# A change to a kernel

A Trainium2 kernel in raw Bass. Each change is traced through the code before it is run; then its result is given, and at the end why.

## The inputs

From the reference program:

~~~python
kernel_name = 'mk_seq_preln_d2_jaxref_r8_3e2ecb'
~~~

The reference program's inputs, by name, type and shape:

~~~text
L0_attn_inputs: float32 [4, 512, 128]
L0_attn_A: float32 [128]
L0_attn_BC: float32 [128, 128]
L0_ffn_wqkv: float32 [2, 128, 1536]
L0_ffn_q_scale: float32 [2, 64]
L0_ffn_k_scale: float32 [2, 64]
L0_ffn_wo: float32 [2, 512, 128]
L0_ffn_ln_g: float32 [2, 128]
L0_ffn_ln_b: float32 [2, 128]
L0_ffn_w1: float32 [2, 128, 682]
L0_ffn_b1: float32 [2, 682]
L0_ffn_w2: float32 [2, 341, 128]
L0_ffn_b2: float32 [2, 128]
L1_attn_Wq: float32 [128, 128]
L1_attn_bq: float32 [128]
L1_attn_Wk: float32 [128, 128]
L1_attn_bk: float32 [128]
L1_attn_Wv: float32 [128, 1024]
L1_attn_bv: float32 [1024]
L1_attn_gamma: float32 [128]
L1_attn_beta: float32 [128]
L1_ffn_gate_w: float32 [128, 32]
L1_ffn_shared_gate_w: float32 [128, 256]
L1_ffn_shared_up_w: float32 [128, 256]
L1_ffn_shared_down_w: float32 [256, 128]
L1_ffn_routed_gate_w: float32 [32, 128, 256]
L1_ffn_routed_up_w: float32 [32, 128, 256]
L1_ffn_routed_down_w: float32 [32, 256, 128]
~~~

## The kernel

This version passes the check below. Parts that the changes do not touch are left out, as marked.

~~~python
import concourse.bass as bass
from concourse import mybir
from contextlib import ExitStack
FP = mybir.dt.float32
BF = mybir.dt.bfloat16
I32 = mybir.dt.int32
U32 = mybir.dt.uint32
ALU = mybir.AluOpType
ACT = mybir.ActivationFunctionType
AX = mybir.AxisListType
P = 128
BATCH, SEQ = 4, 512
TOK = BATCH * SEQ
NT = SEQ // P
# ... lines 15 to 17 left out
BANK = 512
LAYERS, HEADS, DH, WIN = 2, 8, 64, 64
# ... lines 20 to 27 left out
VG = P // GRP
# ... lines 29 to 35 left out
SLOT_TILES = TILES + EXP - 1
AHEAD = 4
LOOP_TILES = -(-SLOT_TILES // AHEAD) * AHEAD
PASSES = LOOP_TILES // AHEAD
UP, XT, BACK, NUM = 2, 3, 1, 2
SLOT_ROWS = (LOOP_TILES + AHEAD) * P
ROW = P + 1
NEG = -1e30
def head_at(j):
    return 2 * (j % HP) + j // HP
def after(it, per_pair, n):
    return it * per_pair + max(n, 0) + 1
COUNTED = {
# ... lines 49 to 56 stand in the diff
    with ExitStack() as ctx:
        def sb(name, shape, dt=FP):
            return ctx.enter_context(nc.sbuf_tensor(name, shape, dt))
        def sem(name):
            return ctx.enter_context(nc.semaphore(name))
        region_a = sb("region_a", [P, EXP * 2 * INTER])
        region_d = sb("region_d", [P, EXP * IC * P + 88])
        region_b = sb("region_b", [P, 10400])
        region_r = sb("region_r", [P, 2 * 4096])
        used = {}
        def part(region, width, dt=FP):
            at = used.get(region.name, 0)
            used[region.name] = at + width
            assert used[region.name] <= region.shape[1], (region.name, used[region.name])
            return region[:, at:at + width]
        KZW = WIN + SEQ
# ... lines 73 to 75 left out
        hnT = [part(region_a, SEQ), sq[:, 0:SEQ]]
        ZEROS = 4 * ROW
        zeros = part(region_a, ZEROS)
        wqkv = [part(region_d, 3 * INNER) for _ in range(LAYERS)]
        wo = [part(region_d, 4 * P).rearrange("p (c n) -> p c n", c=4) for _ in range(LAYERS)]
        w1 = [part(region_d, 2 * HC * HW).rearrange("p (g c n) -> p g c n", g=2, c=HC) for _ in range(LAYERS)]
        w2 = [part(region_d, HC * P).rearrange("p (c n) -> p c n", c=HC) for _ in range(LAYERS)]
        tab_c, tab_s = (part(region_d, LAYERS * NT * 2 * DH).rearrange("p (l t z d) -> p l t z d", l=LAYERS, t=NT, z=2)
                        for _ in range(2))
        qT = [part(region_b, HP * SEQ).rearrange("p (h t) -> p h t", h=HP) for _ in range(2)]
# ... lines 86 to 88 left out
        qn = [region_r[:, (HEADS_LAG + i) * 2 * INNER:(HEADS_LAG + 1 + i) * 2 * INNER] for i in range(2)]
        o_sb = [region_r[:, s * 4096:s * 4096 + 2048].rearrange("p (t n) -> p t n", t=NT) for s in range(2)]
        act = [region_r[0:HW, s * 4096 + 2048:s * 4096 + 3584].rearrange("p (c t) -> p c t", c=HC) for s in range(2)]
        hs = [region_r[:, s * 4096 + 3584:(s + 1) * 4096].rearrange("p (t n) -> p t n", t=NT) for s in range(2)]
        xr = sb("xr", [P, TILES, P])
        y = [sb(f"y{s}", [P, NT, P]) for s in range(2)]
        hT = [sb(f"hT{s}", [P, SEQ]) for s in range(2)]
        pts = [sb(f"pts{i}", [P, HEADS, P]) for i in range(2)]
        hT_scan = [pts[s][:, 0:4, :].rearrange("p h q -> p (h q)") for s in range(2)]
        rot_b = sb("rot_b", [P, 2 * INNER])
        rotb = [rot_b[:, :], region_r[:, 5 * 2 * INNER:6 * 2 * INNER]]
        oT = [sb(f"oT{i}", [P, 4, P]) for i in range(2)]
        ybase = rot_b[:, 0:SEQ].rearrange("p (t c) -> p t c", t=NT)
# ... lines 102 to 107 stand in the diff
        ln_gb = sb("ln_gb", [P, LAYERS, 2])
        b1 = sb("b1", [HW, LAYERS, 2, HC])
        b2 = sb("b2", [P, LAYERS, P])
        stats = [sb(f"stats{i}", [P, NT, 6]) for i in range(2)]
        mv = [sb(f"mv{i}", [P, NT, 2]) for i in range(2)]
        rstd = [sb(f"rstd{i}", [P, NT]) for i in range(2)]
        ssum = sb("ssum", [P, 2 * HEADS])
        ssum_c = sb("ssum_c", [P, 2 * HEADS])
        var_eps = [sb(f"var_eps{i}", [P, NT]) for i in range(2)]
        eps = sb("eps", [P, NT])
        neg_half = sb("neg_half", [P, 2 * HEADS])
        rnorm = sb("rnorm", [P, 2 * HEADS])
        length = part(region_a, 2 * HEADS)
        root = part(region_a, 2 * HEADS)
        newton = part(region_a, 2 * HEADS)
        warm = part(region_a, 1)
        smx = [sb(f"smx{i}", [P, HEADS]) for i in range(2)]
        orec = [sb(f"orec{i}", [P, 2, 4]) for i in range(2)]
        V1_AT = 28 * 2 * INTER
        def stack(region, at):
            return region[:, at:at + H1 * SEQ // 2].bitcast(BF).rearrange("p (h t) -> p h t", h=H1)
        half_st = H1 * SEQ // 2
# ... lines 130 to 143 left out
        ones_f = sb("ones_f", [P, EXP])
        sel = sb("sel", [P, 2, 2 * (VG + 1)])
        ones_row = hT[1][0:NSH, 320:320 + P // 2].bitcast(BF)
        gate_w = hT[1][:, 384:384 + EXP]
        gb1 = sb("gb1", [P, 2])
        bqk = sb("bqk", [P, 2])
        mneg = [sb(f"mneg{i}", [P, H1 * NT]) for i in range(2)]
        shift_r = hT[1][0:H1 * NT, 0:P]
        shift_p = hT[1][0:H1 * NT, P:P + NSH * P // 2].bitcast(BF).rearrange("p (r t) -> p r t", r=NSH)
        arec = sb("arec", [P, 2, 16])
        def part_of(z, r):
            return qk_parts[z][:, 2 - r if z else r, :]
        parts_dram = nc.dram_tensor("parts_dram", (2, 3, P, SEQ), BF).ap()
# ... lines 157 to 185 left out
        exp_of = region_b[0:1, 8864:8864 + LOOP_TILES + AHEAD].bitcast(I32)
        xs_dram = nc.dram_tensor("xs_dram", (SLOT_ROWS, ROW), FP).ap()
        y_dram = nc.dram_tensor("y_dram", (AHEAD + TOK, P), FP).ap()
        base_c = region_r[:, 0:NT * 2 * DH].rearrange("p (t z d) -> p t z d", t=NT, z=2)
        base_s = region_r[:, 512:1024].rearrange("p (t z d) -> p t z d", t=NT, z=2)
        scales = region_r[:, 1024:1024 + LAYERS * 4 * DH].rearrange("p (l c z d) -> p l c z d", l=LAYERS, c=2, z=2)
        mask_f = region_r[:, 2048:2048 + 2 * P].rearrange("p (m k) -> p m k", m=2)
        ps = ctx.enter_context(nc.psum_tensor("ps", [P, 8 * BANK], FP))
        def bank(n, width=BANK, of=1):
            return ps[:, n * BANK:n * BANK + width * of]
        S = {n: sem(n) for n in (
            "x_in", "small_in", "warm", "ones_f", "w_in", "tabs", "idn", "zero_p",
            "ln_turn", "norm_turn", "v_turn", "ln_stats", "ln_mv", "ln_eps", "ln_rstd", "ln_out",
# ... lines 199 to 208 stand in the diff
        st_in = [sem(f"l1_st_in{i}") for i in range(3)]
        sh_in = [sem(f"l1_sh_in{i}") for i in range(3)]
        M = {n: sem("moe_" + n) for n in (
            "zeros", "zeroed", "w_gu", "w_d", "w_in", "w_gate", "lg_used", "tri", "hT_mm", "hT_sb", "logits", "step", "rmax", "esc", "hot", "ranked",
            "rank_mm", "slots", "scaled", "up_mm", "silu", "acted", "down_mm", "x4s", "scattered",
            "sp_turn", "pool_turn", "ids", "xT_mm", "xT_sb", "gu_mm", "r_silu", "r_act", "actT_mm", "actT_sb", "y_mm", "y_sb", "x4")}
        xs_in = [sem(f"moe_xs_in{i}") for i in range(AHEAD)]
        gathered = [sem(f"moe_gathered{i}") for i in range(BATCH)]
        ys_out = [sem(f"moe_ys_out{i}") for i in range(AHEAD)]
        block = ctx.enter_context(nc.Block())
        def experts(engine, step):
            for r in range(AHEAD):
                step(0, r, False)
# ... lines 222 to 267 left out
        def unit(l, s):
            return 2 * l + s
        def ut(l, s, t):
            return 4 * unit(l, s) + t
        UT = 2 * NT
        NU, NUT = 2 * LAYERS, UT * LAYERS
        NLN = 2 + 2 * LAYERS
# ... lines 275 to 283 left out
        def _(sp):
# ... lines 285 to 287 left out
            for dst, src in loads:
                sp.dma_start(dst, src).then_inc(S["small_in"], 16)
            sp.dma_start(scales, A["scales"].partition_broadcast(P)).then_inc(S["small_in"], 16)
            sp.dma_start(b2[:, :, :], A["b2"].partition_broadcast(P)).then_inc(S["small_in"], 16)
            for l in range(LAYERS):
                sp.dma_start(wqkv[l], A["wqkv"][l, :, :]).then_inc(S["w_in"], 16)
                sp.dma_start(wo[l], A["wo"][l, :, :].rearrange("(c p) n -> p c n", p=P)).then_inc(S["w_in"], 16)
                sp.dma_start(w1[l], A["w1"][l, :, :, :, :]).then_inc(S["w_in"], 16)
                sp.dma_start(w2[l][0:HW], A["w2"][l, :, :, :].rearrange("c p n -> p c n")).then_inc(S["w_in"], 16)
            for dst, src in ((wq, A["wq"]), (wk, A["wk"]), (gb1[:, :], A["gb1"]), (bqk[:, :], A["bqk"]),
                             (sel[:, :, :], A["sel"])):
                sp.dma_start(dst, src).then_inc(T["w_in"], 16)
            sp.wait_ge(M["zeros"], 1)
            n_z = SLOT_ROWS // P * ROW // ZEROS
            sp.dma_start(xs_dram.rearrange("(p r) c -> p (r c)", p=P).rearrange("p (n z) -> p n z", z=ZEROS),
                         zeros.unsqueeze(1).to_broadcast([P, n_z, ZEROS])).then_inc(M["zeroed"], 16)
            with sp.Fori(0, PAIRS) as it:
                for l in range(LAYERS):
                    for s in range(2):
                        sp.wait_ge(S["v_sb"], after(it, NUT, ut(l, s, 3) + 1))
                        sp.sem_inc(S["v_turn"], 1)
# ... lines 309 to 319 stand in the diff
            def ones_under(k):
                rows = kst[k][KS:KS + NSH, :, :].rearrange("p h (n t) -> p (h n) t", t=P)
                sp.dma_start(rows, ones_row.unsqueeze(1).to_broadcast([NSH, H1 * NT, P])).then_inc(T["ones"], 16)
            sp.wait_ge(T["ones_row"], 1)
            ones_under(0)
            ones_under(1)
            sp.dma_start(gate_w, A["gate"]).then_inc(M["w_gate"], 16)
            sp.wait_ge(M["zeroed"], 16)
            gu_chunks = [("gu", 2 * c) for c in range(EXP // 2)]
            chunks = gu_chunks[:14] + [("down", 8 * c) for c in range(4)] + gu_chunks[14:]
            for what, b, i in l1_steps():
                k, g = b % 3, 16 * b + i
                if what == "probs" and g % 3 == 1 and chunks:
                    kind, e0 = chunks.pop(0)
                    sp.wait_ge(T["ex"], g)
                    if (kind, e0) == ("gu", 28):
                        sp.wait_ge(T["pv"], 8 * (BATCH - 1))
                        sp.wait_ge(T["v_sb"], BATCH)
# ... lines 338 to 341 left out
                if what == "probs" and g == 48:
                    sp.wait_ge(T["f_mm"], 48)
                    for dst, src in ((consts, A["consts"]), (tri_f, A["tri"]), (sg, A["sg"]), (su, A["su"]),
                                     (sd, A["sd"].rearrange("(c p) n -> p c n", p=P))):
                        sp.dma_start(dst, src).then_inc(M["w_in"], 16)
# ... lines 347 to 372 left out
            def refill(t, j):
                sp.wait_ge(M["xT_mm"], j + 1)
                if not isinstance(j, int):
                    sp.sem_inc(M["sp_turn"], 1)
                sp.wait_ge(M["ids"], j + 1)
                if not isinstance(j, int):
                    sp.sem_inc(M["sp_turn"], 1)
# ... lines 380 to 388 left out
            for b in range(BATCH):
                rows = y_dram[AHEAD + b * SEQ:AHEAD + (b + 1) * SEQ, :].rearrange("(t p) c -> p t c", p=P)
                sp.dma_start(y_g[:, b * NT:(b + 1) * NT, :], rows).then_inc(gathered[b], 16)
            for b in range(BATCH):
                sp.wait_ge(M["x4"], b + 1)
                rows = out[b * SEQ:(b + 1) * SEQ, :].rearrange("(t p) c -> p t c", p=P)
                sp.dma_start(rows, xr[:, b * NT:(b + 1) * NT, :]).then_inc(S["stored"], 16)
            for r in range(AHEAD):
                sp.wait_ge(xs_in[r], 16 * (PASSES + (r < NUM)))
            sp.wait_ge(S["stored"], 16 * BATCH)
        @block.gpsimd
        def _(pool):
            g = nc.gpsimd
            for name in COUNTED["Pool"]:
                pool.sem_inc(S[name], 1)
            g.memset(zeros, 0.0).then_inc(M["zeros"], 1)
            g.memset(ident[:, :], 0.0).then_inc(S["idn"], 1)
# ... lines 406 to 414 stand in the diff
                pool.wait_ge(S["ln_eps"], norms(it, n + 1))
                g.tensor_tensor(rstd[n % 2][:, :], var_eps[n % 2][:, :], neg_half[:, 0:NT], ALU.pow)\
                 .then_inc(S["ln_rstd"], 1)
            for b in range(BATCH):
                power(0, b - BATCH)
            for s in range(2):
                g.memset(kT[s][:, :, 0:WIN], 0.0).then_inc(S["zero_p"], 1)
            for s in range(2):
                g.memset(v_off[s].rearrange("p t h d -> p (t h d)"), 0.0).then_inc(S["zero_p"], 1)
                g.memset(v_al[s][:, :, :, DH:VW], 1.0).then_inc(S["zero_p"], 1)
            pool.wait_ge(S["zero_p"], 6)
            with pool.Fori(0, PAIRS) as it:
                for s in range(2):
                    power(it, s)
                for l in range(LAYERS):
                    def clamp(u):
                        n = UT * l + u
                        pool.wait_ge(S["ssq"], after(it, NUT, n + 1))
                        pool.sem_inc(S["norm_turn"], 1)
                        g.tensor_scalar(ssum_c[:, :], ssum[:, :], 1e-24, None, ALU.max).then_inc(S["ssq_c"], 1)
                    def refine(u):
# ... lines 436 to 441 left out
                        pool.sem_inc(S["norm_turn"], 1)
# ... lines 443 to 445 left out
                    def rotate_half(u, half):
                        t, n = u % NT, UT * l + u
                        src = qn[n % 2].rearrange("p (z h j d) -> p z h j d", z=2, h=HEADS, j=2)[:, :, :, 1 - half, :]
                        dst = rotb[n % 2].rearrange("p (z h j d) -> p z h j d", z=2, h=HEADS, j=2)[:, :, :, half, :]
                        tab = tab_s[:, l, t, :, half * 32:half * 32 + 32].unsqueeze(2).to_broadcast([P, 2, HEADS, 32])
                        g.tensor_tensor(dst, src, tab, ALU.mult).then_inc(S["rot_bb"], 1)
                    clamp(0)
                    refine(0)
                    for u in range(UT):
                        n = UT * l + u
                        pool.wait_ge(S["normed"], after(it, NUT, n + 1))
                        pool.sem_inc(S["norm_turn"], 1)
# ... lines 458 to 463 left out
                    for s in range(2):
                        power(it, ln_ffn(l, s))
                        pool.wait_ge(S["y_out"], after(it, NU, unit(l, s)))
                        pool.wait_ge(S["y_att"], after(it, NU, unit(l, s) + 1))
                        bb = b2[:, l, :].unsqueeze(1).to_broadcast([P, NT, P])
                        last = g.tensor_tensor(ybase[:, :, :], y[s][:, :, :], bb, ALU.add)
                        if l == LAYERS - 1:
                            last.then_inc(S["based_y"], 1)
                            pool.wait_ge(S["based_y"], after(it, 2, s + 1))
                            last = g.tensor_tensor(ybase[:, :, :], ybase[:, :, :], xr_tiles(it, s), ALU.add)
                        last.then_inc(S["based"], 1)
            pool.wait_ge(S["y_out"], after(PAIRS, NU, 0))
# ... lines 476 to 510 left out
            def number(t, i):
                pool.wait_ge(xs_in[t % AHEAD], i * 16 + 16 * (t // AHEAD + 1))
                pool.sem_inc(M["pool_turn"], 1)
# ... lines 514 to 517 left out
            def pool_step(i, r, last):
                if r >= 2 or not isinstance(i, int) or i:
                    pool.wait_ge(ys_out[(r - 2) % AHEAD], i * 16 + 16 * (r >= 2))
                    pool.sem_inc(M["pool_turn"], 1)
# ... lines 522 to 524 left out
                pool.sem_inc(M["pool_turn"], 1)
                pool.wait_ge(M["y_sb"], i * AHEAD + r + 3)
                pool.sem_inc(M["pool_turn"], 1)
# ... lines 528 to 532 left out
        def _(a):
            act_ = nc.scalar.activation
            for name in COUNTED["ACT"]:
                a.sem_inc(S[name], 1)
            a.wait_ge(S["small_in"], 9 * 16)
            a.wait_ge(S["ones_f"], 1)
            with a.Fori(0, PAIRS) as it:
                for l in range(LAYERS):
                    def load_table(function, k):
                        n = 3 * l + k
                        a.wait_ge(S["warm"], after(it, 3 * LAYERS, n))
                        act_(warm, ones_f[:, 0:1], function).then_inc(S["warm"], 1)
                    def lower_half(s):
                        a.wait_ge(S["yT_mm"], after(it, NU, unit(l, s) + 1))
                        act_(hT[s][0:64, :], ps[0:64, 5 * BANK:6 * BANK], ACT.Copy).then_inc(S["hT_lo"], 1)
                    def heads_sb(u):
                        s, t, n = u // NT, u % NT, UT * l + u
                        a.wait_ge(S["qkT_mm"], after(it, NUT, n + 1))
                        cols = slice(t * P, (t + 1) * P)
                        kcols = slice(WIN + t * P, WIN + (t + 1) * P)
                        act_(qT[s][:, :, cols], bank(6).rearrange("p (h t) -> p h t", h=HP), ACT.Copy)
                        act_(kT[s][:, :, kcols], bank(7).rearrange("p (h t) -> p h t", h=HP), ACT.Copy)\
                            .then_inc(S["qkT_sb"], 1)
                    load_table(ACT.Sqrt, 0)
                    lower_half(0)
                    for u in range(UT):
                        s, t, n = u // NT, u % NT, UT * l + u
                        a.wait_ge(S["qk_mm"], after(it, NUT, n + 1))
                        a.wait_ge(S["ssq"], after(it, NUT, n))
                        act_(sq, bank((n % 2) * 2, of=2), ACT.Square).then_inc(S["squared"], 1)
                        a.wait_ge(S["v_mm"], after(it, NUT, n + 1))
                        act_(v_al[s][:, t, :, 0:DH], bank(4).rearrange("p (h d) -> p h d", h=HEADS),
                             ACT.Copy).then_inc(S["v_sb"], 1)
# ... lines 566 to 569 left out
                        a.wait_ge(S["ssq_c"], after(it, NUT, n + 1))
                        act_(length, ssum_c[:, :], ACT.Sqrt).then_inc(S["length"], 1)
                    load_table(ACT.Exp, 1)
                    for u in range(UT - HEADS_LAG, UT):
                        heads_sb(u)
                    for u in range(UT):
                        n = UT * l + u
                        a.wait_ge(S["pT_mm"], after(it, NUT, n + 1))
                        a.wait_ge(S["o_mm"], after(it, NUT, n - 1))
                        act_(pts[n % 2].rearrange("p h q -> p (h q)"), bank(4, of=2), ACT.Exp).then_inc(S["exped"], 1)
                    load_table(ACT.Gelu, 2)
                    for s in range(2):
                        for t in range(NT):
                            n = ut(l, s, t)
                            a.wait_ge(S["oT_mm"], after(it, NUT, n + 1))
# ... lines 585 to 590 stand in the diff
                    for m in range(2 * HC):
                        n = HC * unit(l, 0) + m
                        a.wait_ge(S["up_mm"], after(it, HC * NU, n + 1))
                        a.wait_ge(S["acted"], after(it, HC * NU, n))
                        act_(gel[:, :], ps[0:HW, ((5, 1)[m % 2]) * BANK:((5, 1)[m % 2] + 1) * BANK], ACT.Gelu,
                             bias=b1[:, l, 1, m % HC:m % HC + 1]).then_inc(S["gelued"], 1)
                        if m == HC - 1:
                            normed_sb(1)
            def silu(n):
                a.wait_ge(M["up_mm"], n + 1)
                if n >= 2:
                    a.wait_ge(M["acted"], n - 1)
                act_(silu_s[n % 2], bank(up_banks(n)), ACT.Silu).then_inc(M["silu"], 1)
            a.wait_ge(T["w_in"], 5 * 16)
            a.wait_ge(T["q_bias"], 1)
            for what, b, i in l1_steps():
                if what == "pre":
                    a.wait_ge(T["xn_mm"], b + 1)
                    if b:
                        a.wait_ge(T["v_mm"], b)
                    act_(xn1[:, :], bank(l1_bank[what, b, i]), ACT.Identity, scale=gb1[:, 0:1], bias=gb1[:, 1:2])\
                        .then_inc(T["xn_sb"], 1)
                if what == "qk":
# ... lines 614 to 616 left out
                    for z, scale in enumerate((DK ** -0.5, 1.0)):
                        a.wait_ge(T["qk_mm"], 2 * b + z + 1)
                        src = bank(l1_bank[what, b, i] + z)
                        act_(qk_f[z], src, ACT.Identity, scale=scale, bias=bqk[:, z:z + 1])
                        last = act_(part_of(z, 0), src, ACT.Identity, scale=scale, bias=bqk[:, z:z + 1])
                        last.then_inc(T["part"], 1)
                if what == "split":
                    for z in range(2):
                        a.wait_ge(T["rest"], 2 * b + z + 1)
                        act_(part_of(z, 1), qk_f[z], ACT.Copy).then_inc(T["part"], 1)
                if (what, b) == ("split", 2):
                    a.wait_ge(S["warm"], after(PAIRS, 3 * LAYERS, 0))
                    act_(warm2, ones_f[:, 0:1], ACT.Exp)
                if what == "probs":
# ... lines 631 to 633 left out
                    dst = pt[(i // 2) % 2][:, (i % 2) * 2:(i % 2) * 2 + 2, :].rearrange("p h t -> p (h t)")
                    act_(dst, bank(l1_bank[what, b, i], of=2), ACT.Exp).then_inc(T["ex"], 1)
                if (what, i) == ("probs", 10) or what == "end":
# ... lines 637 to 640 left out
                    act_(at_sb[hg], bank(6 + hg), ACT.Copy).then_inc(T["at_sb"], 1)
                if what == "route":
                    a.wait_ge(M["rmax"], b + 1)
                    act_(esc[:, b * NT:(b + 1) * NT], rmax[:, b * NT:(b + 1) * NT], ACT.Exp, scale=-1.0).then_inc(M["esc"], 1)
                if what == "s_up":
                    silu(IC * b + i)
                if what == "rpre":
                    a.wait_ge(M["hT_mm"], b + 1)
                    act_(hT_m[:, b * SEQ:(b + 1) * SEQ], bank(l1_bank[what, b, i]), ACT.Copy).then_inc(M["hT_sb"], 1)
            for n in range(SHARED_EARLY, BATCH * IC):
                silu(n)
            def tokens_sb(t, j):
# ... lines 653 to 655 left out
                act_(xsT[t % 2], bank(t % 2)[:, 0:P], ACT.Copy).then_inc(M["xT_sb"], 1)
            def gate_sb(t, j):
# ... lines 658 to 660 left out
                act_(silu_r[t % 2], bank(2 + t % 2)[:, 0:INTER], ACT.Silu).then_inc(M["r_silu"], 1)
            def back_sb(t, j):
# ... lines 663 to 665 left out
                act_(actT[t % 2], bank(4 + t % 2)[:, 0:INTER], ACT.Copy).then_inc(M["actT_sb"], 1)
# ... lines 667 to 677 left out
        def _(v):
            d = nc.vector
            for name in COUNTED["DVE"]:
                v.sem_inc(S[name], 1)
            def norm_stats(it, n, src):
                v.sem_inc(S["ln_turn"], 1)
                v.wait_ge(S["ln_out"], norms(it, n - 1))
                v.sem_inc(S["ln_turn"], 1)
# ... lines 686 to 689 left out
                v.sem_inc(S["ln_turn"], 1)
# ... lines 691 to 693 left out
            def norm_apply(it, n, src, dst):
                v.wait_ge(S["ln_mv"], norms(it, n + 1))
                v.wait_ge(S["ln_rstd"], norms(it, n + 1))
                for t in range(NT):
                    last = d.tensor_scalar(dst[:, t, :], src[:, t, :], mv[n % 2][:, t, 0:1],
# ... lines 699 to 707 left out
            def front_apply(b):
                if b >= 2:
                    v.wait_ge(S["xnT_mm"], after(0, 0, b - 1))
                norm_apply(0, b - BATCH, x_of(b), y[b % 2])
            def scan(b):
                v.wait_ge(S["xnT_mm"], after(0, 0, b + 1))
                if b >= 2:
                    v.wait_ge(S["bc_mm"], after(0, 0, b - 1))
                d.tensor_tensor_scan(hT_scan[b % 2], a_col[:, 0:1].to_broadcast([P, SEQ]), bank(6 + b % 2), 0.0,
                                     ALU.mult, ALU.add).then_inc(S["scanned"], 1)
            def recurrence_out(b):
                v.wait_ge(S["bc_mm"], after(0, 0, b + 1))
                d.tensor_tensor(x_of(b), x_of(b), bank(2 + b % 2).rearrange("p (t c) -> p t c", t=NT),
                                ALU.add).then_inc(S["x1"], 1)
            def tables():
                for m in range(2):
                    d.tensor_copy(mask_b[:, m, :], mask_f[:, m, :])
                for l in range(LAYERS):
# ... lines 726 to 730 left out
                v.wait_ge(S["idn"], 2)
# ... lines 732 to 750 left out
            v.wait_ge(S["xnT_mm"], after(0, 0, BATCH))
            with v.Fori(0, PAIRS) as it:
# ... lines 753 to 756 left out
                for l in range(LAYERS):
                    def upper_half(s):
                        v.wait_ge(S["yT_mm"], after(it, NU, unit(l, s) + 1))
                        d.tensor_copy(hT[s][64:P, 1:SEQ], ps[64:P, 5 * BANK:6 * BANK - 1]).then_inc(S["hT_hi"], 1)
                    def squares_sum(u):
                        v.wait_ge(S["squared"], after(it, NUT, UT * l + u + 1))
# ... lines 763 to 773 left out
                    def inverse(u):
                        n = UT * l + u
                        v.wait_ge(S["length"], after(it, NUT, n + 1))
                        v.wait_ge(S["rnormed"], after(it, NUT, n))
                        d.reciprocal(root, length).then_inc(S["root"], 1)
                    def scale_cos(u):
                        t, n = u % NT, UT * l + u
                        v.wait_ge(S["normed"], after(it, NUT, n + 1))
                        v.wait_ge(S["qkT_mm"], after(it, NUT, n - 2))
# ... lines 783 to 791 left out
                    def scores_out(u):
                        n = UT * l + u
                        sc = bank((n % 2) * 2, of=2).rearrange("p (h k) -> p h k", h=HEADS)
                        v.wait_ge(S["s_mm"], after(it, NUT, n + 1))
                        d.tensor_reduce(smx[n % 2][:, :], sc, AX.X, ALU.max).then_inc(S["smax"], 1)
                        v.wait_ge(S["smax"], after(it, NUT, n + 1))
                        v.wait_ge(S["pT_mm"], after(it, NUT, n - 1))
                        d.tensor_tensor(sdiff[n % 2], sc, smx[n % 2][:, :].unsqueeze(2).to_broadcast([P, HEADS, P]),
                                        ALU.subtract).then_inc(S["diffed"], 1)
                    def o_out(u):
                        s, t, n = u // NT, u % NT, UT * l + u
                        ob = bank(6, of=2).rearrange("p (b n) -> p b n", b=2)[:, :, 0:4 * VW]\
                            .rearrange("p b (h d) -> p b h d", h=4)
                        v.wait_ge(S["o_mm"], after(it, NUT, n + 1))
                        d.reciprocal(orec[n % 2][:, :, :], ob[:, :, :, DH]).then_inc(S["o_rec"], 1)
                        v.wait_ge(S["o_rec"], after(it, NUT, n + 1))
                        d.tensor_tensor(o_sb[s][:, t, :].rearrange("p (b h d) -> p b h d", b=2, h=4), ob[:, :, :, 0:DH],
                                        orec[n % 2][:, :, :].unsqueeze(3).to_broadcast([P, 2, 4, DH]), ALU.mult)\
                         .then_inc(S["o_norm"], 1)
                    def y_att(s):
                        v.wait_ge(S["wo_mm"], after(it, NU, unit(l, s) + 1))
# ... lines 813 to 823 stand in the diff
                        v.wait_ge(S["gelued"], after(it, HC * NU, n + 1))
                        b0 = (4, 0)[m % 2]
                        d.scalar_tensor_tensor(out=act[m // HC][:, m % HC, :], in0=ps[0:HW, b0 * BANK:(b0 + 1) * BANK],
                                               scalar=b1[:, l, 0, m % HC:m % HC + 1], in1=gel[:, :], op0=ALU.add,
                                               op1=ALU.mult).then_inc(S["acted"], 1)
                    def y_out(s):
                        v.wait_ge(S["down_mm"], after(it, NU, unit(l, s) + 1))
                        v.wait_ge(S["based"], after(it, NU, unit(l, s) + 1))
                        dst = y[s][:, :, :] if l < LAYERS - 1 else xr_tiles(it, s)
                        d.tensor_tensor(dst, ybase[:, :, :], bank(2 + s).rearrange("p (t c) -> p t c", t=NT),
                                        ALU.add).then_inc(S["y_out"], 1)
                    upper_half(0)
                    squares_sum(0)
                    inverse(0)
# ... lines 838 to 859 left out
                    y_att(0)
                    hs_stats(0)
                    y_att(1)
                    norm_apply(it, ln_ffn(l, 0), hs[0], hs[0])
                    hs_stats(1)
                    norm_apply(it, ln_ffn(l, 1), hs[1], hs[1])
# ... lines 866 to 921 left out
            for what, b, i in l1_steps():
# ... lines 923 to 933 left out
                if what == "val":
                    v.wait_ge(T["v_mm"], b + 1)
# ... lines 936 to 938 left out
                    d.tensor_tensor(v1[b % 3][:, :, :, 0:VG], bank(l1_bank[what, b, i]).rearrange("p (t h g) -> p t h g", t=NT, h=H1),
                                    bvg.rearrange("p (h g) -> p h g", h=H1).unsqueeze(1).to_broadcast([P, NT, H1, VG]),
                                    ALU.add).then_inc(T["v_sb"], 1)
# ... lines 942 to 1028 left out
            v.sem_inc(M["y_sb"], 2)
# ... lines 1030 to 1037 left out
        def _(pe):
            mm, tr = nc.tensor.matmul, nc.tensor.transpose
            for name in COUNTED["PE"]:
                pe.sem_inc(S[name], 1)
            pe.wait_ge(S["idn"], 2)
            def front_T(b):
# ... lines 1044 to 1046 left out
                last.then_inc(S["xnT_mm"], 1)
            def recurrence_mm(b):
                pe.wait_ge(S["scanned"], after(0, 0, b + 1))
                if b >= 2:
                    pe.wait_ge(S["x1"], after(0, 0, b - 1))
                for t in range(NT):
                    last = mm(bank(2 + b % 2)[:, t * P:(t + 1) * P], hT_scan[b % 2][:, t * P:(t + 1) * P], bc_w[:, :],
                              start=True, stop=True)
                last.then_inc(S["bc_mm"], 1)
            front_T(0)
            front_T(1)
            for b in range(BATCH):
                recurrence_mm(b)
                if b + 2 < BATCH:
                    front_T(b + 2)
# ... lines 1062 to 1067 stand in the diff
                for l in range(LAYERS):
                    def stream_T(s):
                        if s == 0:
                            pe.wait_ge(S["acted"], after(it, HC * NU, HC * unit(l, 0)))
                        else:
                            pe.wait_ge(S["hT_lo"], after(it, NU, unit(l, 0) + 1))
                            pe.wait_ge(S["hT_hi"], after(it, NU, unit(l, 0) + 1))
                        if l == 0:
                            pe.wait_ge(S["ln_out"], norms(it, s + 1))
                        else:
                            pe.wait_ge(S["y_out"], after(it, NU, unit(l - 1, s) + 1))
                        for t in range(NT):
                            last = tr(bank(5)[:, t * P:(t + 1) * P], y[s][:, t, :], ident[:, :])
                        last.then_inc(S["yT_mm"], 1)
                    def project_qkv(u):
                        s, t, n = u // NT, u % NT, UT * l + u
                        if t == 0:
                            pe.wait_ge(S["hT_lo"], after(it, NU, unit(l, s) + 1))
                            pe.wait_ge(S["hT_hi"], after(it, NU, unit(l, s) + 1))
                        if u == 1:
                            pe.wait_ge(S["y_out"], after(it, NU, unit(l, 0)))
                        pe.wait_ge(S["normed"], after(it, NUT, n - 1))
                        lhs = hT[s][:, t * P:(t + 1) * P]
                        mm(bank((n % 2) * 2), lhs, wqkv[l][:, 0:INNER], start=True, stop=True)
                        mm(bank((n % 2) * 2 + 1), lhs, wqkv[l][:, INNER:2 * INNER], start=True, stop=True)\
                            .then_inc(S["qk_mm"], 1)
                        pe.wait_ge(S["v_sb"], after(it, NUT, n))
                        mm(bank(4), lhs, wqkv[l][:, 2 * INNER:3 * INNER], start=True, stop=True).then_inc(S["v_mm"], 1)
                    def heads_T(u):
                        n = UT * l + u
                        pe.wait_ge(S["rotated"], after(it, NUT, n + 1))
                        if u == 0:
                            pe.wait_ge(S["hnT_sb"], after(it, NU, unit(l, 0)))
                        pe.wait_ge(S["qkT_sb"], after(it, NUT, n))
# ... lines 1102 to 1105 left out
                        last.then_inc(S["qkT_mm"], 1)
                    def scores(u):
                        s, t, n = u // NT, u % NT, UT * l + u
                        if t == 0:
                            pe.wait_ge(S["qkT_sb"], after(it, NUT, n + NT))
# ... lines 1111 to 1115 left out
                        for par in range(2):
                            mm(bank(b0 + par).rearrange("p (h k) -> p h k", h=HP), ident_b[:, :],
                               mask_b[:, 0 if t else 1, :].unsqueeze(1).to_broadcast([P, HP, P]),
                               start=True, stop=True, skip_group_check=True)
                        for hp in range(HP):
                            for par in range(2):
                                for w in range(2):
                                    q0, rows = t * P + w * WIN, slice(DH * par, DH * (par + 1))
                                    last = mm(bank(b0 + par)[w * WIN:(w + 1) * WIN, hp * P:(hp + 1) * P],
                                              qT[s][rows, hp, q0:q0 + WIN], kT[s][rows, hp, q0:q0 + P],
                                              start=False, stop=True, skip_group_check=True)
                        last.then_inc(S["s_mm"], 1)
                    def probs_T(u):
                        n = UT * l + u
                        pe.wait_ge(S["diffed"], after(it, NUT, n + 1))
                        if u == 0:
                            pe.wait_ge(S["v_sb"], after(it, NUT, UT * (l + 1)))
                        pe.wait_ge(S["exped"], after(it, NUT, n))
                        for h in range(HEADS):
                            last = tr(bank(4 + h // 4)[:, (h % 4) * P:(h % 4 + 1) * P], sdiff[n % 2][:, h, :], ident[:, :])
                        last.then_inc(S["pT_mm"], 1)
                    def values(u):
                        s, t, n = u // NT, u % NT, UT * l + u
                        pe.wait_ge(S["exped"], after(it, NUT, n + 1))
                        if u == 0:
                            pe.wait_ge(S["qkT_sb"], after(it, NUT, UT * (l + 1)))
                        if t == 0:
                            pe.wait_ge(v_off_in[s], it * (LAYERS * 32) + 32 * (l + 1))
                        pe.wait_ge(S["o_norm"], after(it, NUT, n))
                        for j in range(HEADS):
                            h = head_at(j)
                            c0 = (6 + h // 4) * BANK + (h % 4) * VW
                            for w, vals in enumerate((v_off[s], v_al[s])):
                                last = mm(ps[w * WIN:(w + 1) * WIN, c0:c0 + VW], pts[n % 2][:, j, w * WIN:(w + 1) * WIN],
                                          vals[:, t, h, :], start=True, stop=True)
                        last.then_inc(S["o_mm"], 1)
                    def o_T(u):
                        s, t, n = u // NT, u % NT, UT * l + u
                        pe.wait_ge(S["o_norm"], after(it, NUT, n + 1))
                        if u >= 2:
                            pe.wait_ge(S["oT_sb"], after(it, NUT, n - 1))
                        for c in range(4):
                            last = tr(bank(n % 2)[:, c * P:(c + 1) * P], o_sb[s][:, t, c * P:(c + 1) * P], ident[:, :])
                        last.then_inc(S["oT_mm"], 1)
                    def project_o(u):
                        s, t, n = u // NT, u % NT, UT * l + u
                        pe.wait_ge(S["oT_sb"], after(it, NUT, n + 1))
                        for c in range(4):
                            last = mm(bank(2 + s)[:, t * P:(t + 1) * P], oT[n % 2][:, c, :], wo[l][:, c, :],
# ... lines 1165 to 1170 stand in the diff
                            last = tr(bank(6 + s)[:, t * P:(t + 1) * P], hs[s][:, t, :], ident[:, :])
                        last.then_inc(S["hnT_mm"], 1)
                    def up_l0(m):
                        s, c, n = m // HC, m % HC, HC * unit(l, 0) + m
                        if c == 0:
                            pe.wait_ge(S["hnT_sb"], after(it, NU, unit(l, s) + 1))
                        if m >= 2:
                            pe.wait_ge(S["acted"], after(it, HC * NU, n - 1))
                        b0 = (4, 0)[m % 2]
                        for g in range(2):
                            last = mm(ps[0:HW, (b0 + g) * BANK:(b0 + g + 1) * BANK], w1[l][:, g, c, :], hnT[s],
                                      start=True, stop=True)
                        last.then_inc(S["up_mm"], 1)
                    def down_l0(s):
                        pe.wait_ge(S["acted"], after(it, HC * NU, HC * (unit(l, s) + 1)))
                        for t in range(NT):
                            for c in range(HC):
                                last = mm(bank(2 + s)[:, t * P:(t + 1) * P], act[s][:, c, t * P:(t + 1) * P],
# ... lines 1189 to 1200 left out
                    scores(1)
                    heads_T(UT - 1)
                    probs_T(0)
                    for u in range(UT):
                        if u + 2 < UT:
                            scores(u + 2)
                        if u + 1 < UT:
                            probs_T(u + 1)
                        if u == UT - 1:
                            o_T(0)
                        values(u)
                    o_T(1)
                    for u in range(UT):
# ... lines 1214 to 1219 stand in the diff
                        if m == HC - 1:
                            normed_T(1)
                    down_l0(0)
                    down_l0(1)
            pe.wait_ge(T["w_in"], 5 * 16)
            ring = [(S["y_out"], after(PAIRS, NU, 0))] * 3
            def pair_of_banks(what, b, i, reader):
                at = l1_bank[what, b, i] // 2
                pe.wait_ge(*ring[at])
                ring[at] = reader
                return 2 * at
            def values1(b, i):
                hg, kt = i // 4, i % 4
                pe.wait_ge(T["ex"], 16 * b + 2 * i + 2)
                if kt == 0:
                    if b:
                        pe.wait_ge(T["att"], b)
                    if i == 0:
                        pe.wait_ge(T["v_sb"], b + 1)
                for h in range(4):
                    last = mm(ps[32 * h:32 * (h + 1), (6 + hg) * BANK:(7 + hg) * BANK],
                              v1[b % 3][:, kt, 4 * hg + h, :], pt[i % 2][:, h, :], start=(kt == 0), stop=(kt == NT - 1),
                              skip_group_check=True)
                last.then_inc(T["pv"], 1)
            def shared_up(n, n0):
                c, b = n % IC, n // IC
                for z, w in enumerate((sg, su)):
                    last = mm(bank(n0 + z), w[:, c * P:(c + 1) * P], hT_m[:, b * SEQ:(b + 1) * SEQ], start=True, stop=True)
                last.then_inc(M["up_mm"], 1)
            def rank(t0, t1):
                own = slice(t0, t1 if t0 else TILES)
                mm(bank(7).rearrange("p (t e) -> p t e", e=EXP)[:, own, :], tri, hot[:, own, :], start=(t0 == 0),
                   stop=True, skip_group_check=True)
                for t in range(t0, min(t1, TILES - 1)):
                    last = mm(bank(7)[:, (t + 1) * EXP:].rearrange("p (t e) -> p t e", e=EXP), ones_b,
                              hot[:, t, :].unsqueeze(1).to_broadcast([P, TILES - 1 - t, EXP]), start=False, stop=True,
                              skip_group_check=True)
                last.then_inc(M["ranked"], 1)
            def shared_down(b):
# ... lines 1259 to 1263 left out
                for t in range(NT):
                    for c in range(IC):
                        last = mm(bank(6)[:, t * P:(t + 1) * P], act_s[b % 2][:, c, t * P:(t + 1) * P], sd[:, c, :],
                                  start=(c == 0), stop=(c == IC - 1))
                last.then_inc(M["down_mm"], 1)
            for what, b, i in l1_steps():
# ... lines 1270 to 1285 left out
                if what == "qk":
                    n0 = pair_of_banks(what, b, i, (T["part"], 4 * b + 2))
                    pe.wait_ge(T["xn_sb"], b + 1)
                    mm(bank(n0), wq, xn1[:, :], start=True, stop=True).then_inc(T["qk_mm"], 1)
                    mm(bank(n0 + 1), wk, xn1[:, :], start=True, stop=True).then_inc(T["qk_mm"], 1)
                if what == "val":
                    n0 = pair_of_banks(what, b, i, (T["v_sb"], b + 1))
                    pe.wait_ge(T["wv"], 1)
                    for t in range(NT):
                        last = mm(bank(n0)[:, t * P:(t + 1) * P], xn1[:, t * P:(t + 1) * P], wvg, start=True, stop=True)
                    last.then_inc(T["v_mm"], 1)
                if what == "max":
# ... lines 1298 to 1301 left out
                    for j in range(2):
                        q0 = ((i % 2) * 2 + j) * P
                        last = mm(bank(n0 + j), qst[k][0:KS, h, q0:q0 + P], kst[k][0:KS, h, :], start=True, stop=True)
# ... lines 1305 to 1309 left out
                if what == "probs":
# ... lines 1311 to 1315 left out
                    for j in range(2):
                        last = mm(bank(n0 + j), kst[k][0:KS + NSH, h0 + j, kt * P:(kt + 1) * P],
# ... lines 1318 to 1327 left out
                if what == "route":
# ... lines 1329 to 1331 left out
                    for t in range(NT):
                        c0 = b * SEQ + t * P
                        last = mm(bank(n0)[:, t * EXP:(t + 1) * EXP], hT_m[:, c0:c0 + P], gate_w, start=True, stop=True)
                    last.then_inc(M["logits"], 1)
                if what == "end":
                    if b == BATCH - 1:
                        values1(b, 7)
                    for hg in range(2):
                        pe.wait_ge(T["at_sb"], 2 * b + hg + 1)
                        cols = at_sb[hg].rearrange("p (r l) -> p r l", l=GRP)
                        for l in range(GRP):
                            for par in range(2):
                                dst = ps[64 * par:64 * par + 64, (6 + hg) * BANK:(6 + hg) * BANK + 16 * (VG + 1)]\
                                    .rearrange("p (j l g) -> p j l g", j=2, l=GRP)[:, :, l, :]
                                last = mm(dst, cols[:, :, l], sel[:, par, :].rearrange("p (j g) -> p j g", j=2),
# ... lines 1347 to 1353 left out
            for t in range(TILES):
                last = mm(bank(1)[:, 0:EXP], ones_b, hot[:, t, :], start=(t == 0), stop=(t == TILES - 1))
# ... lines 1356 to 1366 left out
            def gate_up(t, i, e):
                pe.wait_ge(M["xT_sb"], i * AHEAD + t + 1)
                mm(bank(2 + t % 2), xsT[t % 2], wgu[:, bass.ds(e, 1), :].rearrange("p a n -> p (a n)"),
# ... lines 1370 to 1375 left out
            def down(t, i, e):
                pe.wait_ge(M["actT_sb"], i * AHEAD + t + 1)
                pe.wait_ge(M["y_sb"], i * AHEAD + t + 1)
                for c in range(IC):
                    last = mm(bank(6 + t % 2)[:, 0:P], actT[t % 2][:, c * P:(c + 1) * P],
# ... lines 1381 to 1405 left out
def rotary_tables(np):
# ... lines 1407 to 1409 left out
    t = np.arange(SEQ, dtype=f)
    fr = t[:, None] * inv[None, :]
    fr = np.concatenate([fr, fr], -1)
    base = (half + f(0.4 * DH)) / f(1.4 * DH)
    power = (t - SEQ // 2) / f(WIN // 2)
    sc = np.power(base[None, :], power[:, None]).astype(f)
# ... lines 1416 to 1434 left out
def arrays_of(np, i):
# ... lines 1436 to 1452 left out
    w1 = np.pad(w1.reshape(LAYERS, P, 2, HID), ((0, 0),) * 3 + ((0, HC * HW - HID),)).reshape(LAYERS, P, 2, HC, HW)
    b1 = np.pad(b1.reshape(LAYERS, 2, HID), ((0, 0),) * 2 + ((0, HC * HW - HID),)).reshape(LAYERS, 2, HC, HW)
    w2 = np.pad(w2, ((0, 0), (0, HC * HW - HID), (0, 0))).reshape(LAYERS, HC, HW, P)
    return {
# ... lines 1457 to 1460 left out
        "scales": c(scales.reshape(LAYERS, 2, 2, DH)),
# ... lines 1462 to 1476 left out
def kernel(**inputs):
# ... lines 1478 to 1488 left out
    return r.results[0]["out_0"].reshape(BATCH, SEQ, P)
~~~

## The check

Each version is built for the chip and then run in the instruction-level simulator with its race detector on. The run must end, and the outputs must be finite and agree with the reference within bounds. A version can fail by a data race, a semaphore race, a deadlock, NaN or inf, wrong values, a read of memory that it has not written, or a refusal by the build. The simulator fills memory that was never written with NaN and refuses most reads of bytes that still belong to an earlier tile. The race detector takes semaphore waits and drains, with what follows from them, as order. Queue order serves between TensorE's matmuls and transposes, except in the row-tile case below; on another engine it does not order a compute instruction's write after an earlier compute instruction's read, whatever the distance. It also counts as data races, when nothing orders them, two engines on one PSUM bank and 32-partition quadrant, reads included; two matmuls from different row tiles of one tiling mode into one bank and quadrant; and two Pool instructions in which different Q7 cores both read or both write the same 16 partitions, the cores being counted from each operand's start partition. A wait on an engine's compute instruction covers its earlier compute instructions. Most reads of SBUF or PSUM bytes last written under another tensor's name are refused, padding included.

## Change 1, to the kernel above

~~~diff
--- before.py
+++ after.py
@@ -49,8 +49,8 @@
     "DVE": ("ln_stats", "ln_mv", "ln_out", "scanned", "x1", "hT_hi", "ssq", "root", "normed", "rot_a", "rotated",
             "smax", "diffed", "o_rec", "o_norm", "y_att", "hs_top", "acted", "y_out"),
     "Pool": ("ln_eps", "ln_rstd", "ssq_c", "newton", "rnormed", "rot_bb", "based_y", "based"),
-    "ACT": ("warm", "hT_lo", "squared", "length", "v_sb", "qkT_sb", "exped", "oT_sb", "hnT_sb", "gelued"),
-    "PE": ("xnT_mm", "bc_mm", "yT_mm", "qk_mm", "v_mm", "qkT_mm", "s_mm", "pT_mm", "o_mm", "oT_mm", "wo_mm", "hnT_mm",
+    "ACT": ("warm", "hT_lo", "squared", "length", "v_sb", "qkT_sb", "exped", "oT_sb", "hs_hi", "hnT_sb", "gelued"),
+    "PE": ("xnT_mm", "bc_mm", "yT_mm", "qk_mm", "v_mm", "qkT_mm", "s_mm", "pT_mm", "o_mm", "oT_mm", "wo_mm", "hs_mm", "hnT_mm",
            "up_mm", "down_mm"),
 }
 def build(nc, A, out):
@@ -102,6 +102,8 @@
         gel = rot_b[0:HW, SEQ:2 * SEQ]
         ident = sb("ident", [P, P])
         ident_b = sb("ident_b", [P, P], BF)
+        down_one = sb("down_one", [P, P])
+        carry = sb("carry", [P, P])
         mask_b = sb("mask_b", [P, 2, P], BF)
         a_col = sb("a_col", [P, 1])
         bc_w = sb("bc_w", [P, P])
@@ -199,10 +201,9 @@
             "xnT_mm", "scanned", "bc_mm", "x1", "yT_mm", "hT_lo", "hT_hi",
             "qk_mm", "v_mm", "squared", "ssq", "ssq_c", "length", "root", "newton", "rnormed", "normed", "rot_a", "rot_bb", "rotated",
             "v_sb", "qkT_mm", "qkT_sb", "s_mm", "smax", "diffed", "pT_mm", "exped", "o_mm",
-            "o_rec", "o_norm", "oT_mm", "oT_sb", "wo_mm", "y_att", "hs_top", "based_y", "based", "hnT_mm", "hnT_sb",
+            "o_rec", "o_norm", "oT_mm", "oT_sb", "wo_mm", "y_att", "hs_top", "hs_mm", "hs_hi", "based_y", "based", "hnT_mm", "hnT_sb",
             "up_mm", "gelued", "acted", "down_mm", "y_out", "stored")}
         v_off_in = [sem(f"v_off_in{s}") for s in range(2)]
-        hs_in = [sem(f"hs_in{s}") for s in range(2)]
         T = {n: sem("l1_" + n) for n in (
             "w_in", "wv_in", "wv", "q_bias", "vv", "ones_row", "zero", "ones", "xn_mm", "xn_sb", "qk_mm", "v_mm", "v_sb", "part", "rest", "parts", "stored",
             "d_mm", "mx", "ms_mm", "ms_part", "ms_sb", "f_mm", "ex", "pv", "at_sb", "sel_mm", "rec", "att", "x3")}
@@ -309,11 +310,6 @@
                         sp.wait_ge(S["o_mm"], after(it, NUT, ut(l, s, 3) + 1 - 2 * NT))
                         sp.dma_start(v_off[s][0:WIN, 1:NT], v_al[s][WIN:P, 0:NT - 1]).then_inc(v_off_in[s], 16)
                         sp.dma_start(v_off[s][WIN:P, :], v_al[s][0:WIN, :]).then_inc(v_off_in[s], 16)
-                    for s in range(2):
-                        sp.wait_ge(S["y_att"], after(it, NU, unit(l, s) + 1))
-                        h = P // 2
-                        sp.dma_start(hs[s][1:P, :, h:P], y[s][0:P - 1, :, h:P]).then_inc(hs_in[s], 16)
-                        sp.dma_start(hs[s][0:1, 1:NT, h:P], y[s][P - 1:P, 0:NT - 1, h:P]).then_inc(hs_in[s], 16)
             sp.wait_ge(S["y_out"], after(PAIRS, NU, 0))
             sp.dma_start(wv_raw, A["wv"]).then_inc(T["wv_in"], 16)
             sp.dma_start(bv_raw, A["bv"].partition_broadcast(P)).then_inc(T["wv_in"], 16)
@@ -406,9 +402,16 @@
             pool.wait_ge(S["idn"], 1)
             g.affine_select(out=ident[:, :], in_=ident[:, :], compare_op=ALU.not_equal, fill=1.0,
                             base=0, pattern=[[-1, P]], channel_multiplier=1).then_inc(S["idn"], 1)
+            g.memset(down_one[:, :], 0.0).then_inc(S["idn"], 1)
+            g.memset(carry[:, :], 0.0).then_inc(S["idn"], 1)
+            pool.wait_ge(S["idn"], 4)
+            g.affine_select(out=down_one[:, :], in_=down_one[:, :], compare_op=ALU.not_equal, fill=1.0,
+                            base=1, pattern=[[-1, P]], channel_multiplier=1).then_inc(S["idn"], 1)
+            g.affine_select(out=carry[:, :], in_=carry[:, :], compare_op=ALU.not_equal, fill=1.0,
+                            base=1 - P, pattern=[[-1, P]], channel_multiplier=1).then_inc(S["idn"], 1)
             g.memset(eps[:, :], EPS)
             g.memset(neg_half[:, :], -0.5).then_inc(S["idn"], 1)
-            pool.wait_ge(S["idn"], 3)
+            pool.wait_ge(S["idn"], 7)
             def power(it, n):
                 pool.wait_ge(S["ln_mv"], norms(it, n + 1))
                 g.tensor_tensor(var_eps[n % 2][:, :], mv[n % 2][:, :, 1], eps[:, 0:NT], ALU.add).then_inc(S["ln_eps"], 1)
@@ -585,6 +588,10 @@
                             act_(oT[n % 2].rearrange("p c t -> p (c t)"), bank(n % 2), ACT.Copy).then_inc(S["oT_sb"], 1)
                     def normed_sb(s):
                         a.wait_ge(S["hnT_mm"], after(it, NU, unit(l, s) + 1))
+                    for s in range(2):
+                        a.wait_ge(S["hs_mm"], after(it, NU, unit(l, s) + 1))
+                        act_(hs[s][:, :, 64:P], bank(6 + s)[:, 0:SEQ // 2].rearrange("p (t c) -> p t c", t=NT),
+                             ACT.Copy).then_inc(S["hs_hi"], 1)
                         act_(hnT[s], bank(6 + s), ACT.Identity, scale=ln_gb[:, l, 0:1],
                              bias=ln_gb[:, l, 1:2]).then_inc(S["hnT_sb"], 1)
                     normed_sb(0)
@@ -813,11 +820,11 @@
                         d.tensor_tensor(y[s][:, :, :], y[s][:, :, :], bank(2 + s).rearrange("p (t c) -> p t c", t=NT),
                                         ALU.add).then_inc(S["y_att"], 1)
                         v.wait_ge(S["y_att"], after(it, NU, unit(l, s) + 1))
-                        d.tensor_copy(hs[s][:, :, 0:64], y[s][:, :, 0:64])
-                        d.memset(hs[s][0:1, 0:1, 64:P], 0.0).then_inc(S["hs_top"], 1)
+                        d.tensor_copy(hs[s][:, :, 0:64], y[s][:, :, 0:64]).then_inc(S["hs_top"], 1)
                     def hs_stats(s):
                         v.wait_ge(S["hs_top"], after(it, NU, unit(l, s) + 1))
-                        v.wait_ge(hs_in[s], it * (LAYERS * 32) + 32 * (l + 1))
+                        v.sem_inc(S["ln_turn"], 1)
+                        v.wait_ge(S["hs_hi"], after(it, NU, unit(l, s) + 1))
                         norm_stats(it, ln_ffn(l, s), hs[s])
                     def gated_l0(m):
                         n = HC * unit(l, 0) + m
@@ -1062,6 +1069,7 @@
             pe.wait_ge(S["x1"], after(0, 0, BATCH))
             pe.wait_ge(S["tabs"], 1)
             pe.wait_ge(S["zero_p"], 6)
+            pe.wait_ge(S["idn"], 7)
             pe.wait_ge(S["small_in"], 9 * 16)
             pe.wait_ge(S["w_in"], 8 * 16)
             with pe.Fori(0, PAIRS) as it:
@@ -1165,6 +1173,12 @@
                                       start=(c == 0), stop=(c == 3))
                         if t == 3:
                             last.then_inc(S["wo_mm"], 1)
+                    def shifted(s):
+                        pe.wait_ge(S["y_att"], after(it, NU, unit(l, s) + 1))
+                        dst = bank(6 + s)[:, 0:SEQ // 2].rearrange("p (t c) -> p t c", t=NT)
+                        mm(dst, down_one[:, :], y[s][:, :, 64:P], start=True, stop=False, skip_group_check=True)
+                        mm(dst[:, 1:NT, :], carry[:, :], y[s][:, 0:NT - 1, 64:P], start=False, stop=True,
+                           skip_group_check=True).then_inc(S["hs_mm"], 1)
                     def normed_T(s):
                         pe.wait_ge(S["ln_out"], norms(it, ln_ffn(l, s) + 1))
                         for t in range(NT):
@@ -1214,6 +1228,9 @@
                         project_o(u)
                         if u + 2 < UT:
                             o_T(u + 2)
+                        if u == UT - 2:
+                            shifted(0)
+                    shifted(1)
                     normed_T(0)
                     for m in range(2 * HC):
                         up_l0(m)
~~~

### Trace

1. The hunks, in order.
   - COUNTED: "hs_hi" joins ACT and "hs_mm" joins PE, so each starts at 1.
   - SBUF: `down_one` and `carry`, [128, 128] fp32, 512 bytes per partition each.
   - Semaphores: `hs_mm` and `hs_hi` are added, the two `hs_in` are removed.
   - SP: the two DMAs per stream that moved y's upper half into hs are removed, with their wait on `y_att`.
   - Pool: two memsets and two `affine_select`s are added; the last `idn` count goes from 3 to 7.
   - ACT: a `for s in range(2)` loop is placed after the first line of `normed_sb`, with a copy out of bank 6+s.
   - DVE: `hs_top` moves to the `tensor_copy`, the one-element memset goes, and `hs_stats` waits on `hs_hi`.
   - PE: a wait for `idn` 7, `shifted(s)` into bank 6+s, and its two calls.

2. Pool constants. The `idn` increments run: memset ident 1, select 2, `down_one` memset 3, `carry` memset 4, two selects 5 and 6, `neg_half` 7. `pool.wait_ge(S["idn"], 4)` stands between memsets and selects. PE's wait for 7 covers both matrices before `pe.Fori`. With base 1 the fill is where p + 1 - j = 0, so `down_one[p, p+1] = 1`. With base -127 it is p = 127, j = 0. The product `lhsT.T @ rhs` gives row m of y from row m-1, and row 0 of tile t from row 127 of tile t-1. Row 0 of tile 0 is 0, which replaces the removed memset. The shift itself is right.

3. `shifted`: are the matmuls legal, and are banks 6 and 7 free? `dst` is 4 x 64 = 256 fp32 columns, inside one bank. The first matmul has `start=True` and writes all 256 columns. The second has `start=False` on columns 64 to 255, where the bits are set, so it adds, as the Trainium skill's PSUM page states for a matmul without `first_mm`. Operands are fp32 in SBUF. The last readers of banks 6 and 7 before it are `o_out` on DVE. `o_T(7)`, issued at u = 5, waits for `o_norm` of tile 7, and `shifted(0)` comes at u = 6. Those reads are therefore finished.

4. Progress to `shifted`. `shifted(0)` waits for `y_att` of stream 0, which needs `wo_mm` from `project_o(3)`, issued before it. `shifted(1)` follows `project_o(7)`. DVE's `hs_stats(0)` waits for `hs_hi`, which ACT raises after `hs_mm` of stream 0. `y_att(1)` follows on DVE and needs only `wo_mm`. No cycle forms here.

5. ACT, with indentation read literally. `def normed_sb(s):` now has one line, the wait on `hnT_mm`. The line `for s in range(2):` stands at the level of `def`, so it ends the function. The unchanged line `act_(hnT[s], bank(6 + s), ACT.Identity, ...)` with `.then_inc(S["hnT_sb"], 1)` is indented like the new copy, so it belongs to the loop. The ACT stream in each layer is thus:
   - wait `hs_mm` (s=0); copy bank 6 columns 0 to 255 into hs[0], `hs_hi`; Identity of the whole of bank 6 into hnT[0], `hnT_sb`;
   - the same for s=1 with bank 7;
   - `normed_sb(0)`, a wait on `hnT_mm` and nothing else.

6. Does something order the Identity read of bank 6 before PE's later write there? The write is `tr(bank(6 + s)[:, t * P:(t + 1) * P], hs[s][:, t, :], ident)` in `normed_T(0)`. It waits for `ln_out` of `ln_ffn(l, 0)`. DVE raises that in `norm_apply` after `hs_stats(0)`, which waits for `hs_hi` = unit + 2 counting the initial 1. That increment is on the copy, one instruction before the Identity. The wait covers ACT's earlier instructions, not the Identity behind it.

7. Other waits that could cover it, for layer 0 of the first pair. `project_o(7)` waits for `oT_sb`, which is earlier on ACT. `shifted(1)` waits for `y_att`, from DVE. The second `hs_hi`, which would cover the s=0 Identity, is awaited only in `hs_stats(1)`; DVE issues it after `norm_apply` of stream 0. The omitted lines of `norm_apply` concern a norm whose printed waits are `ln_mv` and `ln_rstd`; both come from DVE and Pool, whose inputs lie before the Identity. PE's first wait on `hnT_sb` is in `up_l0(0)`, after `normed_T(0)`. Nothing printed orders the two.

8. So ACT reads bank 6, partitions 0 to 127, while PE may write the same bank and quadrants. The Trainium skill's PSUM page says two engines on one bank and quadrant at once raise a collision, and the check counts such a pair as a data race. It is also a plain write against an unordered read of the same columns. For stream 1, `up_l0(m)` from m = 2 waits on `acted`, which follows a Gelu that ACT issues behind both Identities; HC is not printed, so bank 7 may be ordered before `normed_T(1)`. Bank 6 has no such line.

9. Values, independent of the race. hnT[0] receives scale times the raw contents of bank 6: the shifted half in columns 0 to 255, and older data in 256 to 511. `values` fills 4 * VW columns per bank, and the head transposes filled the bank before that, so those columns are written memory. The transposes that `normed_T` makes are read by no one. The feed-forward input is thus wrong, though finite as far as the printed lines show.

10. Does the early `hnT_sb` stop anything? It rises twice per layer as before. `normed_sb(0)` waits for `hnT_mm` from `normed_T(0)`, and PE's `normed_T(1)` comes after `up_l0(HC-1)`, fed by Gelus before `normed_sb(1)`. Each wait is reached, so the run does not hang here.

11. Remaining places. ACT writes hs columns 64 to 127 and DVE 0 to 63, disjoint, both before `hs_stats` through `hs_top` and `hs_hi`. The previous readers of hs, PE's `normed_T`, precede `hs_mm` on PE's in-order queue. The semaphore count is unchanged. SBUF grows by 1 KiB per partition, and the total cannot be formed.

12. Weighing. Two faults come from the same misplaced loop: the unordered read of bank 6 against `normed_T(0)`, and wrong feed-forward input. The race is met in the first layer under any schedule, since no wait orders the pair, and wrong values show only when outputs are compared. The forecast is a data race reported on PSUM bank 6 between ACT's Identity and PE's transposes.

Verdict before the run: it fails with a data race (chance of passing: 2 in 100).

### Result

The version failed with a data race.

~~~text
PsumBankConflict: PSUM bank conflict (core 0): PE WRITE(ps) and the earlier Activation READ(ps) both use PSUM bank 6, partitions 0-31, and nothing orders them: the earlier instruction is Activation instruction #63 and engine PE is only synchronized with Activation instructions through #62.
Prior Instruction I-1395 : ACT Activation out=[dt.float32@region_a_set+9792:[[16384, 128], [1, 512]]] in=[dt.float32@ps_set+3072:[[4096, 128], [1, 512]], dt.float32@ln_gb_set+1:[[4, 128], [1, 1]], dt.float32@ln_gb_set:[[4, 128], [1, 1]], 0] func=ActivationFunctionType.Identity  update:S[hnT_sb]++1
Current Instruction I-4282 :  PE Matmult wait:S[ln_out]>=R[PE_tmp_4279] out=[dt.float32@ps_set+3072:[[4096, 128], [1, 128]]] in=[dt.float32@ident_set:[[128, 128], [1, 128]], dt.float32@region_r_set+3584:[[8192, 128], [1, 128]]] start_tensor_calc=True stop_tensor_calc=True is_transpose=True tile_size=(128, 128) tile_position=(0, 0) 
~~~

## Trying a fix

Steps 5 to 8 found this. Activation #63 is the Identity into `region_a`, reading bank 6; PE's transpose I-4282 knows ACT only through #62, the `hs_hi` copy. The Identity must return to `normed_sb`, behind `hnT_mm`, with the copy loop placed before the function.

~~~diff
--- before.py
+++ after.py
@@ -587,10 +587,10 @@
                             a.wait_ge(S["oT_mm"], after(it, NUT, n + 1))
                             act_(oT[n % 2].rearrange("p c t -> p (c t)"), bank(n % 2), ACT.Copy).then_inc(S["oT_sb"], 1)
-                    def normed_sb(s):
-                        a.wait_ge(S["hnT_mm"], after(it, NU, unit(l, s) + 1))
                     for s in range(2):
                         a.wait_ge(S["hs_mm"], after(it, NU, unit(l, s) + 1))
                         act_(hs[s][:, :, 64:P], bank(6 + s)[:, 0:SEQ // 2].rearrange("p (t c) -> p t c", t=NT),
                              ACT.Copy).then_inc(S["hs_hi"], 1)
+                    def normed_sb(s):
+                        a.wait_ge(S["hnT_mm"], after(it, NU, unit(l, s) + 1))
                         act_(hnT[s], bank(6 + s), ACT.Identity, scale=ln_gb[:, l, 0:1],
                              bias=ln_gb[:, l, 1:2]).then_inc(S["hnT_sb"], 1)
~~~

The last ACT read before each `normed_T(s)` is now the copy that `hs_hi` covers, and DVE's `ln_out` carries that order to PE. Each Identity follows `hnT_mm`, so `hnT_sb` again announces the normalised transpose. The copy of stream 1 waits for `y_att(1)`, which needs only the copy of stream 0, so no cycle forms. Left-out aliases in `region_r` and the values of the fp32 shift, not compared so far, are the remaining risk, and a small one. Chance of passing: 89 in 100.

The patched version passed the check.

The run confirms the patch: race check and output comparison pass, though not on a chip. It cures the fault, adds no order beyond the `hnT_mm` wait that the Identity had before the change, and keeps the whole shift by TensorE; no other printed place needs the move. The forecast's "needs only the copy of stream 0" is false: `y_att(1)` also waits for `wo_mm` of stream 1.

## Why change 1 failed

The check's rule decides: two engines on one PSUM bank and quadrant with nothing ordering them are a race, and a wait on a compute instruction's increment covers that instruction and the engine's compute instructions before it, not the next one. Before the change, the Identity stood behind the wait on `hnT_mm`, which the transposes raise, and no other ACT read of the bank came between the value products and them.

A chip would be harmed even if the accesses never coincide. Identity follows the copy on ACT with no wait between, so unless ACT is held back it reads bank 6 before the transposes exist, and the feed-forward input is wrong (not run). The Trainium skill adds that overlapping accesses to one bank and quadrant raise an error.

The trace in hindsight. The forecast of the verdict was right. Steps 5 and 6 decided it: the indentation, then the wait that stops one instruction short.

Step 9 is false in "scale times the raw contents of bank 6": the call also adds `bias=ln_gb[:, l, 1:2]`. The second fault it names, the wrong feed-forward input, is absent from the patched version, whose outputs passed the comparison; no run shows the failing version's values.

Step 8 left bank 7 open because "HC is not printed", but `act` spans 3584 - 2048 = 1536 columns in chunks of 512, so HC is 3. `up_l0(2)` then waits for the first `acted`, behind both Identities, before `normed_T(1)`, so bank 7 was ordered.

Step 7 partly rested on left-out lines of `norm_apply`; the message settles that they add no order. Its sentence that PE's first wait on `hnT_sb` is in `up_l0(0)` is false: `heads_T(0)` waits on it earlier, but in the first layer of the first pair it asks only for the starting count of 1, so it orders neither Identity.

Step 1 is false in "the one-element memset": `hs[s][0:1, 0:1, 64:P]` is 64 elements of one partition. Nothing in the verdict rested on it.

To carry over. When a block is inserted beside a nested function, read the indentation to see which body the following unchanged lines now belong to. Then check, for each other engine that reads the PSUM bank, that what is awaited before the bank is rewritten covers that engine's last read: the increment may sit on that read or on a later compute instruction of the same engine, not on an earlier one.
